# A change to a kernel

A Trainium2 kernel in raw Bass. Each change is traced through the code before it is run; then its result is given, and at the end why.

## The inputs

From the reference program:

~~~python
kernel_name = 'mk_recurrent_d1_jaxref_r8_0f5f28'
~~~

The reference program's inputs, by name, type and shape:

~~~text
L0_attn_hidden_states: float32 [2, 1024, 512]
L0_attn_Wqkv: float32 [1536, 512]
L0_attn_q_ln_w: float32 [512]
L0_attn_q_ln_b: float32 [512]
L0_attn_k_ln_w: float32 [512]
L0_attn_k_ln_b: float32 [512]
L0_attn_Wout: float32 [512, 512]
L0_ffn_gate_w: int32 [512, 1792]
L0_ffn_gate_z: int32 [4, 1792]
L0_ffn_gate_s: float32 [4, 1792]
L0_ffn_up_w: int32 [512, 1792]
L0_ffn_up_z: int32 [4, 1792]
L0_ffn_up_s: float32 [4, 1792]
L0_ffn_down_w: int32 [1792, 512]
L0_ffn_down_z: int32 [14, 512]
L0_ffn_down_s: float32 [14, 512]
~~~

## The kernel

This version passes the check below. Parts that the changes do not touch are left out, as marked.

~~~python
from collections import Counter
from contextlib import ExitStack
import concourse.bass as bass
from concourse import mybir
F32 = mybir.dt.float32
F32R = mybir.dt.float32r
BF16 = mybir.dt.bfloat16
I32 = mybir.dt.int32
ALU = mybir.AluOpType
ACT = mybir.ActivationFunctionType
AX = mybir.AxisListType
P = 128
BATCH, SEQ, D = 2, 1024, 512
HEADS, HD = 32, 16
INNER = 1792
TOK = BATCH * SEQ
TILES = TOK // P
KT = D // P
IT = INNER // P
GH = 4
GROUPS = HEADS // GH
NG = BATCH * GROUPS
QT = SEQ // P
VW = HD + 1
JOBS = 12
HALF = INNER // 2
NHALF = 2 * JOBS
CLIP = 8.0
EPS = 1e-5
SCALE = HD ** -0.5
ROWS_MAX = 108
ROWS = 111
SGU = 2 * KT * IT
DN = KT * IT
LNC = 4 * KT
def build(nc, x, wproj, lnw, w_all, z_all, s_all, ident_in, identb_in, tri_in, behind_in, qrows, krows, out):
    stk = nc.dram_tensor("stk", [2, BATCH, P, KT, 3, SEQ], BF16).ap()
    vscr = nc.dram_tensor("vscr", [BATCH, QT, P, GROUPS, GH * VW], F32).ap()
    x_t = x.rearrange("b (t p) d -> (b t) p d", p=P)
    out_t = out.rearrange("b (t p) d -> (b t) p d", p=P)
    with ExitStack() as ctx:
        def sem(name):
            return ctx.enter_context(nc.semaphore(name))
        def sb_in(c):
            return lambda name, shape, dt: c.enter_context(nc.sbuf_tensor(name, shape, dt))
        sb = sb_in(ctx)
        bank = [ctx.enter_context(nc.psum_tensor(f"bank{n}", [P, 512], F32)) for n in range(4)]
        pair = [ctx.enter_context(nc.psum_tensor(f"pair{n}", [P, 2, 512], F32)) for n in range(2)]
# ... lines 49 to 56 left out
        tri = sg0
        mx0 = sb("mx0", [P, GH, 4], F32)
        mx1 = sb("mx1", [P, 2, GH, 4], F32)
        s_sb = sb("s_sb", [P, 4, 512], F32)
        xin_c = sb("xin_c", [P, 4, D], F32)
        oin_v = sb("oin_v", [P, QT * GH * VW], F32)
        def as_slot(t, **sizes):
            flat = t[:, :, :].rearrange("p k s -> p (k s)").bitcast(BF16)
            return flat.rearrange("p (b j s) -> p b j s", j=GH, **sizes)
        qs, ks = [as_slot(s_sb, b=2)], [as_slot(xin_c, b=1)[:, 0]]
        vs = [oin_v[:, :].rearrange("p (t w) -> p t w", t=QT)]
        with ExitStack() as ca:
# ... lines 69 to 75 left out
            res = sa("res", [P, 2, D], F32)
            parts = [None, sa("parts1", [P, 2, KT, 3, 2 * P], BF16)]
            vst = sa("vst", [P, 2, HEADS, VW], F32)
            qk = sa("qk", [P, 2, D], F32)
# ... lines 80 to 94 left out
        with ExitStack() as cb:
            sbb = sb_in(cb)
            pr = [sbb(f"pr{n}", [P, GH, 512], F32) for n in range(3)]
            ot = sbb("ot", [P, 512], F32)
            zst = sbb("zst", [P, HALF], F32)
            sst = sbb("sst", [P, HALF], F32)
            qs.append(sbb("qs1", [P, 2, GH, 512], BF16))
            ks.append(sbb("ks1", [P, GH, SEQ], BF16))
            vs.append(sbb("vs1", [P, QT, GH * VW], F32))
            behind = sbb("behind", [P, P], BF16)
            dneg = sbb("dneg", [P, 16], F32)
            dres = sbb("dres", [P, 16], F32)
            d3 = sbb("d3", [P, 3, 16], BF16)
            dt_sb = [sbb(f"dt{n}", [48, P], BF16) for n in range(2)]
            rec = sbb("rec", [P, 2, 4, GH], F32)
        with ExitStack() as cc:
            sc = sb_in(cc)
            xc_hi = sc("xc_hi", [P, KT, 512], F32R)
            xc_lo = sc("xc_lo", [P, KT, 512], F32R)
            acc = [[sc(f"gate{n}", [P, 512], F32) for n in range(3)], [sc("up0", [P, 512], F32), sg0]]
            h_hi = [sc(f"h_hi{n}", [P, 512], F32R) for n in range(4)]
            h_lo = [sc(f"h_lo{n}", [P, 512], F32R) for n in range(4)]
            tmp = [oin_v[:, 0:512]] + [sc(f"tmp{n}", [P, 512], F32)[:, :] for n in (1, 2)]
            with ExitStack() as c1:
                yt = [sb_in(c1)(f"yt{n}", [P, 512], F32) for n in range(KT)]
            with ExitStack() as c2:
                of_hi, of_lo = zip(*[[sb_in(c2)(f"{name}{n}", [P, 512], F32R) for name in ("of_hi", "of_lo")] for n in (0, 1)])
        stk_in = [[sem(f"stk_in{n}_{b}") for b in range(2)] for n in range(2)]
        LOADS = (16 * 15, 16 * 14)
        def load_v(sp, i, s):
            sp.dma_start(vs[s][:, :, :], vscr[i // GROUPS, :, :, i % GROUPS, :].rearrange("t p w -> p t w"))\
              .then_inc(stk_in[s][0], 16)
        def load_half(eng, i, s, b, which):
            cols = slice(b * 512, (b + 1) * 512)
            p0 = (i % 2) * 64
            g = i % GROUPS
            src = stk[which, bass.ds(i // GROUPS, 1), bass.ds(p0, 64), bass.ds(g // 2, 1), :, :]\
                .rearrange("a (j c) k w s -> w c (a j) (k s)", j=GH)
            for r, both in enumerate(((0, 0), (1, 0), (2, 0), (0, 1), (1, 1), (0, 2))):
                rows = slice(r * HD, (r + 1) * HD)
                dst = (qs[s][rows, b, :, :], ks[s][rows, :, cols])[which]
                eng.dma_start(dst, src[both[which]][:, :, cols]).then_inc(stk_in[s][b], 16)
            extra, dst = ((qrows, qs[s][96:ROWS_MAX, b, :, :]), (krows, ks[s][96:ROWS, :, cols]))[which]
            eng.dma_start(dst, extra[bass.ds(g, 1), :, :, cols].rearrange("a p j s -> (a p) j s")).then_inc(stk_in[s][b], 16)
        def load(sp, i, s, b, values=True):
            load_half(sp, i, s, b, 0)
            load_half(sp, i, s, b, 1)
            if b == 0 and values:
                load_v(sp, i, s)
        m_full, m_free, mx1_done, tri_done = sem("m_full"), sem("m_free"), sem("mx1_done"), sem("tri_done")
        b_m, b_o = bank[0:3], bank[3]
        STEPS = [(qb, kt, max(0, (kt - 4 * qb) * P)) for qb in (1, 0) for kt in range(4 * qb + 4)]
        NSTEP = len(STEPS)
        FIRST = 8
        diag = [kt >= 4 * qb for qb, kt, _ in STEPS]
        def pieces(tiles):
            return [(qt, j, k0, min(512, (qt + 1) * P - k0))
                    for qt in tiles for j in range(GH) for k0 in range(0, (qt + 1) * P, 512)]
        EARLY = sorted(pieces(range(4, 8)), key=lambda pc: -pc[2])
        LATE = pieces(range(4))
        HEAD = 8
        OWN = LATE[HEAD:]
        HEAD_ORDER = LATE[:HEAD // 2] + EARLY + LATE[HEAD // 2:HEAD]
        PREP = len(HEAD_ORDER)
        PLACES = 3 * NSTEP
        PLAN = (
            "4u 5u 3", "4u", "6u",
            "5u 2", "3 2", "4u 3",
            "7u", "7u 3", "2 7u",
            "O0", "6u 4u", "2 6u",
            "5u", "6u 7u", "5 4",
            "6", "4 5", "D0 5",
            "6", "7 6", "5u",
            "4", "7", "5",
            "7 7", "4 6", "",
            "1", "O1 0", "0",
            "D1 1", "", "0",
            "", "1 1", "0",
        )
        assert len(PLAN) == PLACES
        heads_of = Counter()
        def item(token):
            if token[0] in "DO":
                return token
            j, qt = heads_of[token], int(token[0])
            heads_of[token] += 1
            k0 = 512 if token[-1] == "u" else 0
            return qt, j, k0, min(512, (qt + 1) * P - k0)
        plan = [[item(token) for token in row.split()] for row in PLAN]
        in_order = [x for row in plan for x in row]
        assert sorted(x for x in in_order if not isinstance(x, str)) == sorted(EARLY + LATE)
        place_of = {x: h // 3 for h, row in enumerate(plan) for x in row}
        of_kind = {name: [x for x in in_order if x in lot] for name, lot in
                   (("own", OWN), ("early", EARLY), ("head", LATE[:HEAD]),
                    ("upper", [x for x in EARLY if x[2]]), ("lower", [x for x in EARLY + LATE[:HEAD] if not x[2]]))}
        JOB_AT, JOB2_AT = 3, 8
        def present(x, i):
            if x == "O0":
                return i > 0
            if x in ("D0", "O1") or x in OWN:
                return True
            return i < NG - 1
        ring_of = [[x for x in in_order if present(x, i)] for i in range(NG)]
        ring_of[NG - 1].append("last O0")
        place_in = [{x: n for n, x in enumerate(r)} for r in ring_of]
        first_in = [PREP + sum(len(r) for r in ring_of[:i]) for i in range(NG)]
        def number(i, x):
            return first_in[i] + place_in[i][x]
        def ring_bank(i, x):
            return b_m[number(i, x) % 3]
        def take(dve, pc, b, n):
            qt, j, k0, w = pc
            src = b[:, 0:w]
            dst = mx0[:, j, qt:qt + 1] if qt < 4 else mx1[:, k0 // 512, j, qt - 4:qt - 3]
            dve.wait_ge(m_full, n + 1)
            if k0 + w == (qt + 1) * P:
                dve.tensor_tensor_reduce(out=src, in0=src, in1=tri[:, 512 - w:512], scale=1.0,
                                         scalar=-3.0e38, op0=ALU.add, op1=ALU.max, accum_out=dst).then_inc(m_free, 1)
            else:
                dve.tensor_reduce(dst, src, AX.X, ALU.max).then_inc(m_free, 1)
        def score(pe, s, pc, b, n, banks=3):
            qt, j, k0, w = pc
            if not (isinstance(n, int) and n < banks):
                pe.wait_ge(m_free, n - banks + 1)
            pe.matmul(b[:, 0:w], qs[s][0:ROWS_MAX, qt // 4, j, (qt % 4) * P:(qt % 4 + 1) * P],
                      ks[s][0:ROWS_MAX, j, k0:k0 + w], start=True, stop=True).then_inc(m_full, 1)
        def over_halves(dve, n):
            dve.wait_ge(m_free, n)
            dve.tensor_tensor(mx1[:, 0, :, :], mx1[:, 0, :, :], mx1[:, 1, :, :], ALU.max).then_inc(mx1_done, 1)
# ... lines 224 to 240 left out
        exp_done, pv_done = sem("exp_done"), sem("pv_done")
        d_chain, d_copied, d0_in, d1_in = sem("d_chain"), sem("d_copied"), sem("d0_in"), sem("d1_in")
        ot_done, rec_done, o_clear = sem("ot_done"), sem("rec_done"), sem("o_clear")
        z_in, z_conv, w_ready = sem("z_in"), sem("z_conv"), sem("w_ready")
        sdn_in = sem("sdn_in")
        LAST = TILES // 2 - 1
        W_COLS = slice(2 * D, 3 * D), slice(0, 2 * D)
# ... lines 248 to 250 left out
        A_COUNTS = {8: (0, 2, 0), 9: (0, 2, 0), 11: (2, 2, 2), 12: (2, 2, 2), 13: (2, 2, 3), 14: (2, 2, 3), 15: (2, 2, 2, 2, 2)}
# ... lines 252 to 257 left out
        FIRST_EARLY, LAST_EARLY = HEAD // 2, HEAD // 2 + len(EARLY) - 1
        def wo_parts(t):
            return {2: (0, 1), 3: (2, 3)}.get(t, ())
        def residual(dve, t, a):
            s, u = t // 2 % 2, t % 2
            dve.wait_ge(part_h, 2 * t + a + 1)
            if t > 0:
                dve.wait_ge(part_l, 2 * t - 1 + a)
            dve.tensor_tensor(res[:, a, :].rearrange("p (k s) -> p k s", k=KT), lnt[:, a, :].rearrange("p (k s) -> p k s", k=KT),
                              parts[s][:, a, :, 0, u * P:(u + 1) * P], ALU.subtract).then_inc(part_r, 1)
        def low(pool, t, a):
            s, u = t // 2 % 2, t % 2
            pool.wait_ge(part_m, 2 * t + a + 1)
            pool.tensor_tensor(parts[s][:, a, :, 2, u * P:(u + 1) * P], res[:, a, :].rearrange("p (k s) -> p k s", k=KT),
                               parts[s][:, a, :, 1, u * P:(u + 1) * P], ALU.subtract).then_inc(part_l, 1)
        def store_v(sp, t):
            sp.wait_ge(v_clip, t + 1)
            sp.dma_start(vscr[t // QT, t % QT], vst[:, t % 2, :, :].rearrange("p (g h) w -> p g (h w)", g=GROUPS))\
              .then_inc(v_out[t % 2], 16)
        def clip_v(pool, t):
            pool.wait_ge(v_copy, t + 1)
            v = vst[:, t % 2, :, 0:HD]
            pool.tensor_scalar(v, v, CLIP, -CLIP, ALU.min, ALU.max).then_inc(v_clip, 1)
        def store_parts(sp, c):
            sp.wait_ge(part_l, 4 * c + 4)
            for a in range(2):
                dst = stk[a, c // 4, :, :, :, (c % 4) * 2 * P:(c % 4 + 1) * 2 * P]
                sp.dma_start(dst.rearrange("p k w s -> p (k w) s"), parts[c % 2][:, a, :, :, :].rearrange("p k w s -> p (k w) s"))\
                  .then_inc(part_out[c % 2], 16)
        def pairs_stored(sp, pairs):
            for n in range(2):
                sp.wait_ge(part_out[n], 32 * ((pairs + 1 - n) // 2))
        def chain(pool, mx, n):
            pool.tensor_scalar(dneg[:, :], mx.rearrange("p j t -> p (j t)"), -1.0, None, ALU.mult).then_inc(d_chain, 1)
            pool.wait_ge(d_chain, 5 * n + 1)
            pool.tensor_copy(d3[:, 0, :], dneg[:, :]).then_inc(d_chain, 1)
            pool.wait_ge(d_chain, 5 * n + 2)
            pool.tensor_tensor(dres[:, :], dneg[:, :], d3[:, 0, :], ALU.subtract).then_inc(d_chain, 1)
            pool.wait_ge(d_chain, 5 * n + 3)
            pool.tensor_copy(d3[:, 1, :], dres[:, :]).then_inc(d_chain, 1)
            pool.wait_ge(d_chain, 5 * n + 4)
            pool.tensor_tensor(d3[:, 2, :], dres[:, :], d3[:, 1, :], ALU.subtract).then_inc(d_chain, 1)
        def trans_d(pe, n, to, done):
            pe.wait_ge(d_chain, 5 * n + 5)
            pe.transpose(to[0:48, 0:P // 2].bitcast(BF16), d3[:, :, :].rearrange("p a b -> p (a b)"), identb[:, :])\
              .then_inc(done, 1)
        def send_d(act, s, b, done):
            act.dma_start(qs[s][ROWS_MAX:ROWS, b, :, :].rearrange("a j (t c) -> a (j t) c", c=P), dt_sb[b][:, :])\
               .then_inc(done, 16)
        def send_d1(act, s, count, n, src):
            act.wait_ge(s_full[0], count)
            act.activation(dt_sb[1][:, :], src[0:48, 0:P // 2].bitcast(BF16), ACT.Copy).then_inc(d_copied, 1)
            act.wait_ge(d_copied, n)
            send_d(act, s, 1, d1_in)
        with nc.Block() as block:
            @block.sync
            def _(sp):
# ... lines 315 to 323 left out
                for t in range(TILES):
# ... lines 325 to 334 left out
                    elif t == 10:
# ... lines 336 to 338 left out
                        load(sp, 0, 0, 1)
                        sp.wait_ge(stk_in[0][0], LOADS[0] - 16)
                        load_v(sp, 0, 0)
                    elif t in (12, 13):
# ... lines 343 to 350 left out
            def _(pool):
# ... lines 352 to 354 left out
                def x_rs(t):
                    pool.wait_ge(x_mv, t + 1)
                    pool.tensor_scalar(vex[:, 0:1], mvx[:, t % 2, 1:2], EPS, None, ALU.add).then_inc(x_var, 1)
                    pool.wait_ge(x_var, t + 1)
                    pool.tensor_tensor(xrstd[:, t:t + 1], vex[:, 0:1], mhalf[:, :], ALU.pow).then_inc(x_rstd, 1)
                def qk_rs(t, a):
                    pool.wait_ge(qk_mv, 2 * t + a + 1)
                    pool.tensor_scalar(vex[:, 1 + a:2 + a], mvq[:, a, 1:2], EPS, None, ALU.add).then_inc(qk_var, 1)
                    pool.wait_ge(qk_var, 2 * t + a + 1)
                    pool.tensor_tensor(rsq[:, a:a + 1], vex[:, 1 + a:2 + a], mhalf[:, :], ALU.pow).then_inc(qk_rstd, 1)
# ... lines 365 to 389 left out
            def _(act):
                def x_hi(t):
                    act.wait_ge(xt_ps, t + 1)
                    if t > 1:
                        act.wait_ge(proj_k, t - 1)
                        act.wait_ge(proj_v, t - 1)
                    act.activation(xt_hi[:, t % 2, :, :].rearrange("p k s -> p (k s)"), b_xt[:, :], ACT.Copy)\
                       .then_inc(xhi_done, 1)
                def copy_v(t):
                    act.wait_ge(proj_v, t + 1)
                    if t > 1:
                        act.wait_ge(v_out[t % 2], 16 * (t // 2))
                    act.activation(vst[:, t % 2, :, 0:HD], b_v[:, :].rearrange("p (h d) -> p h d", h=HEADS), ACT.Copy)\
                       .then_inc(v_copy, 1)
                def affine(t, a):
                    act.wait_ge(qk_ps, 2 * t + a + 1)
                    if t > 0:
                        act.wait_ge(part_r, 2 * t - 1 + a)
                    for kt in range(KT):
                        at_w, at_b = (SGU + (2 * a + n) * KT + kt for n in range(2))
                        op = act.activation(lnt[:, a, kt * P:(kt + 1) * P], b_t[a][:, kt * P:(kt + 1) * P], ACT.Identity,
                                            bias=sgu[:, at_b:at_b + 1], scale=sgu[:, at_w:at_w + 1])
                    op.then_inc(aff_done, 1)
                def high(t, a):
                    s, u = t // 2 % 2, t % 2
                    act.wait_ge(aff_done, 2 * t + a + 1)
                    if t % 2 == 0 and t > 3:
                        act.wait_ge(part_out[s], 32 * (t // 4))
                    act.activation(parts[s][:, a, :, 0, u * P:(u + 1) * P], lnt[:, a, :].rearrange("p (k s) -> p k s", k=KT), ACT.Copy)\
                       .then_inc(part_h, 1)
                def mid(t, a):
                    s, u = t // 2 % 2, t % 2
                    act.wait_ge(part_r, 2 * t + a + 1)
                    act.activation(parts[s][:, a, :, 1, u * P:(u + 1) * P], res[:, a, :].rearrange("p (k s) -> p k s", k=KT), ACT.Copy)\
                       .then_inc(part_m, 1)
                for kt in range(KT):
                    act.wait_ge(raw_in[kt], 16)
                    for cols in W_COLS:
                        act.activation(wq_hi[:, kt, cols], raw_qkv[:, kt, cols], ACT.Copy).then_inc(whi_done, 1)
                    if kt == 1:
                        x_hi(0)
# ... lines 431 to 461 left out
                def x_stats(t):
                    dve.wait_ge(x_in[t % 2], 16 * (t // 2) + 16)
                    dve.bn_stats(st6x[:, :], xin[:, t % 2, :]).then_inc(x_stat, 1)
                def x_aggr(t):
                    dve.wait_ge(x_stat, t + 1)
                    dve.bn_aggr(mvx[:, t % 2, :], st6x[:, :]).then_inc(x_mv, 1)
                def keep_mean(t):
                    dve.wait_ge(x_mv, t + 1)
                    dve.tensor_copy(xmean[:, t:t + 1], mvx[:, t % 2, 0:1])
                def x_norm(t):
                    dve.wait_ge(x_rstd, t + 1)
                    if t > 0:
                        dve.wait_ge(xt_ps, t)
                    dve.tensor_scalar(xn[:, :], xin[:, t % 2, :], mvx[:, t % 2, 0:1], xrstd[:, t:t + 1],
                                      ALU.subtract, ALU.mult).then_inc(xn_done, 1)
                def x_lo(t):
                    dve.wait_ge(xhi_done, t + 1)
                    dve.tensor_tensor(xt_lo[:, t % 2, :, :].rearrange("p k s -> p (k s)"), b_xt[:, :],
                                      xt_hi[:, t % 2, :, :].rearrange("p k s -> p (k s)").bitcast(F32), ALU.subtract)\
                       .then_inc(xlo_done, 1)
                def clip(t, a):
                    dve.wait_ge((proj_q, proj_k)[a], t + 1)
                    if t > 0:
                        dve.wait_ge(qk_ps, 2 * t - 1 + a)
                    dve.tensor_scalar(qk[:, a, :], (b_q, b_k)[a][:, :], CLIP, -CLIP, ALU.min, ALU.max).then_inc(qk_clip, 1)
                def stats(t, a):
                    dve.wait_ge(qk_clip, 2 * t + a + 1)
                    dve.bn_stats(st6q[:, a, :], qk[:, a, :]).then_inc(qk_stat, 1)
                def aggr(t, a):
                    dve.wait_ge(qk_stat, 2 * t + a + 1)
                    dve.bn_aggr(mvq[:, a, :], st6q[:, a, :]).then_inc(qk_mv, 1)
                def norm(t, a):
                    dve.wait_ge(qk_mv, 2 * t + a + 1)
                    dve.wait_ge(qk_rstd, 2 * t + a + 1)
                    dve.tensor_scalar(qk[:, a, :], qk[:, a, :], mvq[:, a, 0:1], rsq[:, a:a + 1],
                                      ALU.subtract, ALU.mult).then_inc(qk_ln, 1)
                def maxima(t, place):
                    for n in a_plan.get((t, place), ()):
                        if n == 0:
                            dve.wait_ge(tri_done, 16)
                        take(dve, HEAD_ORDER[n], b_a[n % 2], n)
# ... lines 503 to 556 left out
            def _(pe):
                def x_trans(t):
                    pe.wait_ge(xn_done, t + 1)
                    if t > 0:
                        pe.wait_ge(xlo_done, t)
                    for kt in range(KT):
                        mm = pe.transpose(b_xt[:, kt * P:(kt + 1) * P], xn[:, kt * P:(kt + 1) * P], ident[:, :])
                    mm.then_inc(xt_ps, 1)
                def project(t, n):
# ... lines 566 to 570 left out
                    for kt in range(KT):
                        if t < 1:
                            pe.wait_ge(wlo_done, 2 * kt + (1 if n == 2 else 2))
                        for i, (l, r) in enumerate(((xt_lo, wq_hi), (xt_hi, wq_lo), (xt_hi, wq_hi))):
                            mm = pe.matmul(b[:, :], l[:, t % 2, kt, :], r[:, kt, cols],
                                           start=(kt == 0 and i == 0), stop=(kt == KT - 1 and i == 2))
                    mm.then_inc(done, 1)
                def qk_trans(t):
                    for a in range(2):
                        pe.wait_ge(qk_ln, 2 * t + a + 1)
                        if t > 0:
                            pe.wait_ge(aff_done, 2 * t - 1 + a)
                        elif a == 1:
                            pe.wait_ge(sgu_done, 1)
                        for kt in range(KT):
                            mm = pe.transpose(b_t[a][:, kt * P:(kt + 1) * P], qk[:, a, kt * P:(kt + 1) * P], ident[:, :])
                        mm.then_inc(qk_ps, 1)
                def maxima(t, place):
                    for n in a_plan.get((t, place), ()):
                        if n == 0:
                            pe.wait_ge(stk_in[0][0], LOADS[0] - 16)
                        if n == FIRST_EARLY:
                            pe.wait_ge(stk_in[0][1], LOADS[1])
                        score(pe, 0, HEAD_ORDER[n], b_a[n % 2], n, banks=2)
                pe.wait_ge(cst_in, 32)
# ... lines 596 to 621 left out
                maxima(t, 4)
                pe.wait_ge(stk_in[0][0], LOADS[0])
        xc_in, xn_vec, xuse_p = [sem(f"xc_in{n}") for n in range(4)], sem("xn_vec"), sem("xuse_p")
        def load_x(sp, b, u):
            sp.dma_start(xin_c[:, u, :], x_t[4 * b + u]).then_inc(xc_in[u], 16)
        Z_IN = (32, 64, 96)
        def half_of(ip, n):
            return (2 * ip, 2 * ip + 1, 2 * NHALF // 3 + ip)[n]
        def w_half(ip, n):
            return w_d[:, ip * HALF:(ip + 1) * HALF] if n == 2 else w_gu[:, (2 * ip + n) * HALF:(2 * ip + n + 1) * HALF]
        EXTRA = 1
        PV0 = 3
        def full(i, e, p):
            return NSTEP * i + e + 1 + (p == 0)
        def groups(body):
            for i in range(NG):
                body(i, i % 2, i // 2, None if i < NG - 2 else i == NG - 1)
        with nc.Block() as block:
            @block.sync
            def _(sp):
                def half_job(ip, n):
                    jj = half_of(ip, n)
                    if 3 * ip + n > 0:
                        sp.wait_ge(w_ready, 3 * ip + n)
                    sp.dma_start(zst[:, :].bitcast(I32), z_all[bass.ds(jj, 1), :].to_broadcast([P, HALF])).then_inc(z_in, 16)
                    sp.dma_start(sst[:, :].bitcast(I32), w_all[bass.ds(jj, 1)].rearrange("a p c -> (a p) c"))\
                      .then_inc(z_in, 16)
                store_v(sp, TILES - 1)
                half_job(0, 0)
                store_parts(sp, LAST)
                for n in range(2):
                    sp.wait_ge(v_out[n], 8 * TILES)
                pairs_stored(sp, LAST + 1)
                def body(i, s, ip, last):
                    if i > 0:
                        half_job(ip, s)
                    if last:
                        sp.wait_ge(pv_done, PV0 + NSTEP * i)
                        for u in range(4):
                            load_x(sp, 0, u)
                        sp.dma_start(oin_v[0:DN, 0:P], s_all[4 * KT:, :].rearrange("h (i p) -> (h i) p", p=P)).then_inc(sdn_in, 16)
                    if s == 1:
                        half_job(ip, 2)
                    if last is None:
                        sp.wait_ge(s_full[1], full(i, FIRST - 1, 1))
                        load_half(sp, i + 2, s, 1, 1)
                        sp.wait_ge(s_full[1], full(i, NSTEP - 1, 1))
                        load_half(sp, i + 2, s, 0, 1)
                        sp.wait_ge(pv_done, PV0 + NSTEP * i + NSTEP)
                        load_v(sp, i + 2, s)
                groups(body)
            @block.gpsimd
            def _(pool):
                pool.sem_inc(ot_done, EXTRA)
                pool.sem_inc(pv_done, PV0)
                def job(ip, n):
                    pool.wait_ge(z_conv, 3 * ip + n + 1)
                    pool.tensor_tensor(w_half(ip, n), sst[:, :], zst[:, :], ALU.subtract).then_inc(w_ready, 1)
                clip_v(pool, TILES - 1)
                t, half = TILES - 1, slice(P, 2 * P)
                for a in range(2):
                    pool.wait_ge(part_r, 2 * t + a + 1)
                    pool.tensor_copy(parts[1][:, a, :, 1, half], res[:, a, :].rearrange("p (k s) -> p k s", k=KT)).then_inc(part_m, 1)
                    low(pool, t, a)
                def body(i, s, ip, last):
                    pool.wait_ge(m_free, number(i, of_kind["own"][-1]) + 1)
                    if i == 0:
                        pool.wait_ge(s_full[0], 1)
                    else:
                        pool.wait_ge(m_full, number(i - 1, "D1") + 1)
                    chain(pool, mx0[:, :, :], 2 * i + 1)
                    job(ip, s)
                    if not last:
                        pool.wait_ge(mx1_done, i + 2)
                        pool.wait_ge(m_full, number(i, "D0") + 1)
                        chain(pool, mx1[:, 0, :, :], 2 * i + 2)
                    if s == 1:
                        job(ip, 2)
                groups(body)
            @block.scalar
            def _(act):
                def exps(i, e, p):
                    w = 512 - STEPS[e][2]
                    act.wait_ge(s_full[p], full(i, e, p))
                    act.wait_ge(pv_done, NSTEP * i + e + 1)
                    act.activation(pr[e % 3][:, 2 * p:2 * p + 2, 0:w], pair[p][:, :, 0:w], ACT.Exp, scale=SCALE)\
                       .then_inc(exp_done, 1)
                def copy_o(i, k):
                    act.wait_ge(pv_done, PV0 + NSTEP * i + (FIRST, NSTEP)[k])
                    act.activation(ot[:, :], b_o[:, :], ACT.Copy).then_inc(ot_done, 1)
                def convert(ip, n):
                    act.wait_ge(z_in, Z_IN[2] * ip + Z_IN[n])
                    act.activation(sst[:, :], sst[:, :].bitcast(I32), ACT.Copy)
                    act.activation(zst[:, :], zst[:, :].bitcast(I32), ACT.Copy).then_inc(z_conv, 1)
                def body(i, s, ip, last):
                    for e in range(NSTEP):
                        if e == place_of["D0"] + 2:
                            act.wait_ge(m_free, number(i, "D0") + 1)
                            send_d(act, s, 0, d0_in)
                        if e == place_of["D1"] + 1 and not last:
                            act.wait_ge(m_free, number(i, "D1") + 1)
                            send_d(act, 1 - s, 1, d1_in)
                        if e == JOB_AT:
                            convert(ip, s)
                        if e == JOB2_AT and s == 1:
                            convert(ip, 2)
                        exps(i, e, 0)
                        exps(i, e, 1)
                        if last is None and e in (FIRST - 1, NSTEP - 1):
                            load_half(act, i + 2, s, 1 if e < FIRST else 0, 0)
                        if e == 0 and i > 0:
                            copy_o(i - 1, 1)
                        if e == FIRST:
                            copy_o(i, 0)
                groups(body)
                copy_o(NG - 1, 1)
            @block.vector
            def _(dve):
                def normalise(i, k, n):
                    qb = 1 - k
                    dve.wait_ge(m_full, n + 1)
                    dve.wait_ge(part_out[1], 16 * (LAST + 1))
                    dve.wait_ge(v_out[1], 8 * TILES)
                    src = b_m[n % 3][:, :].rearrange("p (t j w) -> p t j w", t=4, j=GH)
                    dve.reciprocal(rec[:, k, :, :], src[:, :, :, HD]).then_inc(rec_done, 1)
                    dve.wait_ge(rec_done, 2 * i + k + 1)
                    dst = o_sb[:, bass.ds(i // GROUPS, 1), 4 * qb:4 * qb + 4, bass.ds((i % GROUPS) * GH * HD, GH * HD)]\
                        .rearrange("p a t (j d) -> p (a t) j d", j=GH)
                    dve.tensor_tensor(dst, src[:, :, :, 0:HD], rec[:, k, :, :].unsqueeze(3).to_broadcast([P, 4, GH, HD]),
                                      ALU.mult).then_inc(m_free, 1)
                def read(i, x):
                    n = number(i, x)
                    if x in ("D0", "D1"):
                        dve.wait_ge(m_full, n + 1)
                        dve.tensor_copy(dt_sb[int(x[1])][:, :], ring_bank(i, x)[0:48, 0:P // 2].bitcast(BF16)).then_inc(m_free, 1)
                    elif x == "O1":
                        normalise(i, 0, n)
                    elif x == "O0":
                        normalise(i - 1, 1, n)
                    else:
                        if x == of_kind["early"][0]:
                            dve.wait_ge(d_chain, 10 * i + 1)
# ... lines 764 to 769 left out
                for a in range(2):
                    residual(dve, TILES - 1, a)
                def body(i, s, ip, last):
                    for x in in_order:
                        if present(x, i):
                            read(i, x)
                groups(body)
                normalise(NG - 1, 1, number(NG - 1, "last O0"))
            @block.tensor
            def _(pe):
                def fill(i, s, x):
                    n = number(i, x)
                    if x in ("D0", "D1"):
                        pe.wait_ge(m_free, n - 2)
                        trans_d(pe, 2 * i + (1, 2)[int(x[1])], ring_bank(i, x), m_full)
                    elif x == "O1":
                        trans_o(i, 0, n)
                    elif x == "O0":
                        trans_o(i - 1, 1, n)
                    elif x in OWN:
                        score(pe, s, x, ring_bank(i, x), n)
                    else:
                        if x == of_kind["upper"][0]:
                            pe.wait_ge(stk_in[1 - s][1], LOADS[1] * (i // 2 + 1 + s))
                        if x == of_kind["lower"][0]:
                            pe.wait_ge(stk_in[1 - s][0], LOADS[0] * (i // 2 + 1 + s))
                        score(pe, 1 - s, x, ring_bank(i, x), n)
                def second(i, s, e, p):
                    qb, kt, c0 = STEPS[e]
                    if i > 0 or e > 0:
                        pe.wait_ge(exp_done, 2 * NSTEP * i + 2 * e - 1 + p)
                    for jj in range(2):
                        j = 2 * p + jj
                        mm = pe.matmul(pair[p][:, jj, 0:512 - c0], ks[s][0:ROWS, j, kt * P:(kt + 1) * P],
                                       qs[s][0:ROWS, qb, j, c0:512], start=True, stop=not diag[e])
                    if diag[e]:
                        for jj in range(2):
                            mm = pe.matmul(pair[p][:, jj, 0:P], identb[:, :], behind[:, :], start=False, stop=True)
                    mm.then_inc(s_full[p], 1)
                def pv(i, s, e):
                    qb, kt, c0 = STEPS[e]
                    pe.wait_ge(exp_done, 2 * NSTEP * i + 2 * e + 2)
                    if kt == 0:
                        pe.wait_ge(ot_done, EXTRA + 2 * i + 1 - qb)
                    for j in range(GH):
                        mm = pe.matmul(b_o[32 * j:32 * j + VW, c0:512], vs[s][:, kt, j * VW:(j + 1) * VW],
                                       pr[e % 3][:, j, 0:512 - c0], start=(kt == 0), stop=(kt == 4 * qb + 3),
                                       tile_position=(0, 32 * j))
                    mm.then_inc(pv_done, 1)
                def trans_o(i, k, n):
                    to = b_m[n % 3]
                    pe.wait_ge(m_free, n - 2)
                    pe.wait_ge(ot_done, EXTRA + 2 * i + k + 1)
                    for t in range(4):
                        mm = pe.transpose(to[:, t * P:(t + 1) * P], ot[:, t * P:(t + 1) * P], ident[:, :])
                    mm.then_inc(m_full, 1)
                pe.wait_ge(o_clear, 1)
                pe.wait_ge(mask_in, 16)
                def body(i, s, ip, last):
                    for e in range(NSTEP):
                        if e == 0:
# ... lines 831 to 847 left out
        def w_col(n, k, it):
            at = (n * KT + k) * INNER + it * P
            return w_gu[:, at:at + P]
        def scale_of(n, k, it):
            at = (n * KT + k) * IT + it
            return sgu[:, at:at + 1]
        def w_down(it, t):
            return w_d[:, it * D + t * P:it * D + (t + 1) * P]
        def scale_down(it, t):
            n = it * KT + t
            return sdn[n // 32][:, n % 32:n % 32 + 1]
        FIRST_DOWN, BY_COPY, BY_VECTOR = "first", "copy", "vector"
        def reader(it, t):
            if it == 0:
                return FIRST_DOWN
            return BY_VECTOR if it == IT - 1 or t == 3 else BY_COPY
        def count(kinds, b, it, t):
            per = [(m, u) for m in range(IT) for u in range(KT) if reader(m, u) in kinds]
            return b * len(per) + per.index((it, t)) + 1
# ... lines 867 to 876 left out
        NB = TOK // 512
        GB = [pair[n // 2][:, n % 2, :] for n in range(4)]
        NJ = 2 * KT
        def bank_read(eng, b, it, t):
            if reader(it, t) == BY_VECTOR:
                eng.wait_ge(dn_vec, count((BY_VECTOR,), b, it, t))
            else:
                eng.wait_ge(dn_copy, count((FIRST_DOWN, BY_COPY), b, it, t))
        def summed(eng, b, it, t):
            if reader(it, t) == BY_VECTOR:
                eng.wait_ge(dn_vec, count((BY_VECTOR,), b, it, t))
            elif reader(it, t) == BY_COPY:
                eng.wait_ge(dn_pool, count((BY_COPY,), b, it, t))
            else:
                eng.wait_ge(dn_copy, count((FIRST_DOWN, BY_COPY), b, it, t))
        def loads(b, again):
            if not again:
                return 32 * b if b else 16
            return 32 * b + 48 if b < NB - 1 else 32 * b + 32
        with nc.Block() as block:
            @block.sync
            def _(sp):
                def store(b, u):
                    if b == NB - 1 and u % 2:
                        sp.wait_ge(y_add, u // 2 + 1)
                    else:
                        sp.wait_ge(xuse_p, 4 * b + (u // 2 if b == NB - 1 else u) + 1)
                    sp.dma_start(out_t[4 * b + u], s_sb[:, u, :]).then_inc(o_stored[u], 16)
                for u in range(4):
# ... lines 906 to 919 left out
            def _(pool):
                def h_low(b, it):
                    n = IT * b + it
                    pool.wait_ge(hh_done, n + 1)
                    pool.tensor_tensor(h_lo[n % 4][:, :], acc[0][n % 3][:, :], h_hi[n % 4][:, :].bitcast(F32), ALU.subtract)\
                        .then_inc(hl_done, 1)
                def add_down(b, it, t):
                    if b < 0 or reader(it, t) != BY_COPY:
                        return
                    n = count((BY_COPY,), b, it, t) - 1
                    pool.wait_ge(dn_copy, count((FIRST_DOWN, BY_COPY), b, it, t))
                    summed(pool, b, it - 1, t)
                    pool.tensor_tensor(yt[t][:, :], yt[t][:, :], tmp[n % 3], ALU.add).then_inc(dn_pool, 1)
                def add_x(b, u):
                    last = b == NB - 1
                    if b < 0 or last and u % 2:
                        return
                    pool.wait_ge(y_mul, 4 * b + u + 1)
                    pool.wait_ge(xc_in[u], loads(b, True))
                    pool.tensor_tensor(s_sb[:, u, :], s_sb[:, u, :], xin_c[:, u, :], ALU.add).then_inc(xuse_p, 1)
                for b in range(NB):
# ... lines 941 to 968 left out
            def _(act):
                def copy(dst, src):
                    return act.activation(dst, src, ACT.Copy)
                def hi_o(b, u):
                    act.wait_ge(o_tr, 4 * b + u + 1)
                    copy(of_hi[u % 2][:, :], y[u][:, :]).then_inc(o_hi, 1)
                def hi_x(b, u):
                    act.wait_ge(xc_tr, 4 * b + u + 1)
                    copy(xc_hi[:, :, u * P:(u + 1) * P], pair[u // 2][:, u % 2, :].rearrange("p (k c) -> p k c", k=KT)).then_inc(xc_h, 1)
                def copy_s(b, u):
                    act.wait_ge(s_proj, 4 * b + u + 1)
                    if b > 0:
                        act.wait_ge(o_stored[u], 16 * b)
                    copy(s_sb[:, u, :], y[u][:, :]).then_inc(s_cp, 1)
                def first(b, it, n):
                    m = IT * b + it
                    if n == 0 and m > 2:
                        act.wait_ge(hl_done, m - 2)
                    if n == 1 and m > 1:
                        act.wait_ge(h_mul, m - 1)
                    act.wait_ge(gu_done, NJ * m + n + 1)
                    act.activation(acc[n][m % (3 - n)][:, :], GB[n], ACT.Copy, scale=scale_of(n, 0, it)).then_inc(ev_first, 1)
                def silu(b, it):
                    m = IT * b + it
                    act.wait_ge(ev_add, (NJ - 2) * m + NJ - 3)
                    act.activation(acc[0][m % 3][:, :], acc[0][m % 3][:, :], ACT.Silu).then_inc(silu_done, 1)
                def h_high(b, it):
                    m = IT * b + it
                    act.wait_ge(h_mul, m + 1)
                    if m > 3:
                        act.wait_ge(dn_done, KT * (m - 3))
                    copy(h_hi[m % 4][:, :], acc[0][m % 3][:, :]).then_inc(hh_done, 1)
                def copy_down(b, it, t):
                    if b < 0 or reader(it, t) == BY_VECTOR:
                        return
                    act.wait_ge(dn_done, KT * (IT * b + it) + t + 1)
                    if it == 0:
                        dst = yt[t][:, :]
                    else:
                        n = count((BY_COPY,), b, it, t) - 1
                        dst = tmp[n % 3]
                        if n > 2:
                            act.wait_ge(dn_pool, n - 2)
                    act.activation(dst, y[t][:, :], ACT.Copy, scale=scale_down(it, t)).then_inc(dn_copy, 1)
                def silu_y(b, u):
                    act.wait_ge(y_tr, 4 * b + u + 1)
                    act.activation(y[u][:, :], y[u][:, :], ACT.Silu).then_inc(y_silu, 1)
# ... lines 1016 to 1087 left out
            def _(dve):
                def norm(b, u):
                    t = 4 * b + u
                    dve.wait_ge(xc_in[u], loads(b, False))
                    dve.tensor_scalar(xin_c[:, u, :], xin_c[:, u, :], xmean[:, t:t + 1], xrstd[:, t:t + 1],
                                      ALU.subtract, ALU.mult).then_inc(xn_vec, 1)
                def lo_o(b, u):
                    dve.wait_ge(o_hi, 4 * b + u + 1)
                    dve.tensor_tensor(of_lo[u % 2][:, :], y[u][:, :], of_hi[u % 2][:, :].bitcast(F32), ALU.subtract).then_inc(o_lo, 1)
                def lo_x(b, u):
                    dve.wait_ge(xc_h, 4 * b + u + 1)
                    cols = slice(u * P, (u + 1) * P)
                    dve.tensor_tensor(xc_lo[:, :, cols], pair[u // 2][:, u % 2, :].rearrange("p (k c) -> p k c", k=KT),
                                      xc_hi[:, :, cols].bitcast(F32), ALU.subtract).then_inc(xc_l, 1)
                def add(b, it, j):
                    m, n, k = IT * b + it, j % 2, j // 2
                    dve.wait_ge(gu_done, NJ * m + j + 1)
                    if k == 1:
                        dve.wait_ge(ev_first, 2 * m + n + 1)
                    else:
                        dve.wait_ge(ev_add, (NJ - 2) * m + j - 3)
                    a = acc[n][m % (3 - n)][:, :]
                    dve.scalar_tensor_tensor(out=a, in0=GB[j % 4], scalar=scale_of(n, k, it), in1=a, op0=ALU.mult, op1=ALU.add)\
                       .then_inc(ev_add, 1)
                def adds(b, it, lo, hi):
                    for j in range(lo, hi + 1):
                        add(b, it, j)
                def gate(b, it):
                    m = IT * b + it
                    dve.wait_ge(silu_done, m + 1)
                    dve.wait_ge(ev_add, (NJ - 2) * (m + 1))
                    a = acc[0][m % 3][:, :]
                    dve.tensor_tensor(a, a, acc[1][m % 2][:, :], ALU.mult).then_inc(h_mul, 1)
                def sum_down(b, it, t):
                    if b < 0 or reader(it, t) != BY_VECTOR:
                        return
                    dve.wait_ge(dn_done, KT * (IT * b + it) + t + 1)
                    summed(dve, b, it - 1, t)
                    dve.scalar_tensor_tensor(out=yt[t][:, :], in0=y[t][:, :], scalar=scale_down(it, t), in1=yt[t][:, :],
                                             op0=ALU.mult, op1=ALU.add).then_inc(dn_vec, 1)
                def mul_y(b, u):
                    if b < 0:
                        return
                    dve.wait_ge(y_silu, 4 * b + u + 1)
                    dve.tensor_tensor(s_sb[:, u, :], y[u][:, :], s_sb[:, u, :], ALU.mult).then_inc(y_mul, 1)
# ... lines 1133 to 1185 left out
                for u in range(4):
                    mul_y(b, u)
                    if u % 2:
                        dve.wait_ge(y_mul, 4 * b + u + 1)
                        dve.wait_ge(xc_in[u], loads(b, True))
                        dve.tensor_tensor(s_sb[:, u, :], s_sb[:, u, :], xin_c[:, u, :], ALU.add).then_inc(y_add, 1)
            @block.tensor
            def _(pe):
                def trans_o(b, u):
                    if b > 0:
                        pe.wait_ge(y_mul, 4 * (b - 1) + u + 1)
                    elif u == 0:
                        pe.wait_ge(sdn_done, 2)
                    t = 4 * b + u
                    for k in range(KT):
                        mm = pe.transpose(y[u][:, k * P:(k + 1) * P], o_sb[:, t // QT, t % QT, k * P:(k + 1) * P], ident[:, :])
                    mm.then_inc(o_tr, 1)
                def trans_x(b, u):
                    pe.wait_ge(xn_vec, 4 * b + u + 1)
                    if b > 0:
                        pe.wait_ge(ev_add, (NJ - 2) * IT * b + u - 3)
                    for k in range(KT):
                        mm = pe.transpose(GB[u][:, k * P:(k + 1) * P], xin_c[:, u, k * P:(k + 1) * P], ident[:, :])
                    mm.then_inc(xc_tr, 1)
                def trans_y(b, u):
                    if b < 0:
                        return
                    if u == 0:
                        for t in range(KT):
                            summed(pe, b, IT - 1, t)
                    for t in range(KT):
                        mm = pe.transpose(y[u][:, t * P:(t + 1) * P], yt[t][:, u * P:(u + 1) * P], ident[:, :])
                    mm.then_inc(y_tr, 1)
                def s_project(b, u, half):
                    if half == 0:
                        pe.wait_ge(o_lo, 4 * b + u + 1)
                    hi, lo = of_hi[u % 2], of_lo[u % 2]
                    for k in (2 * half, 2 * half + 1):
                        cols = slice(k * P, (k + 1) * P)
                        for n, (l, r) in enumerate(((lo, wo_hi), (hi, wo_lo), (hi, wo_hi))):
                            mm = pe.matmul(y[u][:, :], l[:, cols], r[:, k, :], start=(k == 0 and n == 0), stop=(k == KT - 1 and n == 2))
                    if half == 1:
                        mm.then_inc(s_proj, 1)
                def gate_up(b, it, pair_of):
                    for j in (2 * pair_of, 2 * pair_of + 1):
# ... lines 1231 to 1241 left out
                        pe.matmul(GB[j % 4], w, xc_lo[:, k, :], start=True, stop=False)
                        pe.matmul(GB[j % 4], w, xc_hi[:, k, :], start=False, stop=True).then_inc(gu_done, 1)
                def down(b, it, t):
                    if b < 0:
                        return
                    n = IT * b + it
                    if t == 0:
                        pe.wait_ge(hl_done, n + 1)
                    if it == 0:
                        pe.wait_ge(s_cp, 4 * b + t + 1)
                    else:
                        bank_read(pe, b, it - 1, t)
                    pe.matmul(y[t][:, :], w_down(it, t), h_lo[n % 4][:, :], start=True, stop=False)
                    pe.matmul(y[t][:, :], w_down(it, t), h_hi[n % 4][:, :], start=False, stop=True).then_inc(dn_done, 1)
                for u in range(4):
                    trans_x(0, u)
# ... lines 1258 to 1327 left out
    def bits(a):
        return (np.ascontiguousarray(a, np.float32).view(np.uint32) >> 16).astype(np.uint16)
    def bf(a):
        u = np.ascontiguousarray(a, np.float32).view(np.uint32).astype(np.uint64)
        return ((u + 0x7FFF + ((u >> 16) & 1)) & 0xFFFF0000).astype(np.uint32).view(np.float32)
# ... lines 1333 to 1346 left out
        for i, part in enumerate((h[n], mid[n], low[n])):
# ... lines 1348 to 1353 left out
def kernel(L0_attn_hidden_states, L0_attn_Wqkv, L0_attn_q_ln_w, L0_attn_q_ln_b, L0_attn_k_ln_w, L0_attn_k_ln_b,
# ... lines 1355 to 1359 left out
    A = np.asarray
    def packed(gate, up, down, rows):
        d = A(down).reshape(IT, rows, D).transpose(1, 0, 2).reshape(rows, KT, INNER).transpose(1, 0, 2)
        return np.ascontiguousarray(np.concatenate([A(gate).reshape(KT, rows, INNER), A(up).reshape(KT, rows, INNER), d]))
# ... lines 1364 to 1376 left out
    for name, a in arrays.items():
        dt = BF16 if a.dtype == np.uint16 else mybir.dt.from_np(a.dtype)
        if a.dtype == np.uint16:
            aps[name] = nc.dram_tensor(f"in_{name}", a.shape, mybir.dt.from_np(a.dtype), kind="ExternalInput").ap().bitcast(BF16)
        else:
            aps[name] = nc.dram_tensor(f"in_{name}", a.shape, dt, kind="ExternalInput").ap()
    out = nc.dram_tensor("out", (BATCH, SEQ, D), F32, kind="ExternalOutput").ap()
# ... lines 1384 to 1388 left out
~~~

## The check

Each version is built for the chip and then run in the instruction-level simulator with its race detector on. The run must end, and the outputs must be finite and agree with the reference within bounds. A version can fail by a data race, a semaphore race, a deadlock, NaN or inf, wrong values, a read of memory that it has not written, or a refusal by the build. The simulator fills memory that was never written with NaN and refuses most reads of bytes that still belong to an earlier tile. The race detector takes semaphore waits and drains, with what follows from them, as order. Queue order serves between TensorE's matmuls and transposes, except in the row-tile case below; on another engine it does not order a compute instruction's write after an earlier compute instruction's read, whatever the distance. It also counts as data races, when nothing orders them, two engines on one PSUM bank and 32-partition quadrant, reads included; two matmuls from different row tiles of one tiling mode into one bank and quadrant; and two Pool instructions in which different Q7 cores both read or both write the same 16 partitions, the cores being counted from each operand's start partition. A wait on an engine's compute instruction covers its earlier compute instructions. Most reads of SBUF or PSUM bytes last written under another tensor's name are refused, padding included.

## Change 1, to the kernel above

~~~diff
--- before.py
+++ after.py
@@ -124,21 +124,20 @@
         def load_v(sp, i, s):
             sp.dma_start(vs[s][:, :, :], vscr[i // GROUPS, :, :, i % GROUPS, :].rearrange("t p w -> p t w"))\
               .then_inc(stk_in[s][0], 16)
-        def load_half(eng, i, s, b, which):
+        def load(sp, i, s, b, values=True):
             cols = slice(b * 512, (b + 1) * 512)
             p0 = (i % 2) * 64
-            g = i % GROUPS
-            src = stk[which, bass.ds(i // GROUPS, 1), bass.ds(p0, 64), bass.ds(g // 2, 1), :, :]\
-                .rearrange("a (j c) k w s -> w c (a j) (k s)", j=GH)
             for r, both in enumerate(((0, 0), (1, 0), (2, 0), (0, 1), (1, 1), (0, 2))):
                 rows = slice(r * HD, (r + 1) * HD)
-                dst = (qs[s][rows, b, :, :], ks[s][rows, :, cols])[which]
-                eng.dma_start(dst, src[both[which]][:, :, cols]).then_inc(stk_in[s][b], 16)
-            extra, dst = ((qrows, qs[s][96:ROWS_MAX, b, :, :]), (krows, ks[s][96:ROWS, :, cols]))[which]
-            eng.dma_start(dst, extra[bass.ds(g, 1), :, :, cols].rearrange("a p j s -> (a p) j s")).then_inc(stk_in[s][b], 16)
-        def load(sp, i, s, b, values=True):
-            load_half(sp, i, s, b, 0)
-            load_half(sp, i, s, b, 1)
+                src = stk[:, bass.ds(i // GROUPS, 1), bass.ds(p0, 64), bass.ds((i % GROUPS) // 2, 1), :, :]
+                for a, dst in enumerate((qs[s][rows, b, :, :], ks[s][rows, :, cols])):
+                    part = src[a].rearrange("a (j c) k w s -> w c (a j) (k s)", j=GH)[both[a]]
+                    sp.dma_start(dst, part[:, :, cols]).then_inc(stk_in[s][b], 16)
+            g = i % GROUPS
+            sp.dma_start(qs[s][96:ROWS_MAX, b, :, :], qrows[bass.ds(g, 1), :, :, cols].rearrange("a p j s -> (a p) j s"))\
+              .then_inc(stk_in[s][b], 16)
+            sp.dma_start(ks[s][96:ROWS, :, cols], krows[bass.ds(g, 1), :, :, cols].rearrange("a p j s -> (a p) j s"))\
+              .then_inc(stk_in[s][b], 16)
             if b == 0 and values:
                 load_v(sp, i, s)
         m_full, m_free, mx1_done, tri_done = sem("m_full"), sem("m_free"), sem("mx1_done"), sem("tri_done")
@@ -158,18 +157,18 @@
         PREP = len(HEAD_ORDER)
         PLACES = 3 * NSTEP
         PLAN = (
-            "4u 5u 3", "4u", "6u",
-            "5u 2", "3 2", "4u 3",
-            "7u", "7u 3", "2 7u",
-            "O0", "6u 4u", "2 6u",
-            "5u", "6u 7u", "5 4",
-            "6", "4 5", "D0 5",
-            "6", "7 6", "5u",
-            "4", "7", "5",
-            "7 7", "4 6", "",
-            "1", "O1 0", "0",
-            "D1 1", "", "0",
-            "", "1 1", "0",
+            "2 2", "2", "4u",
+            "2 6u", "3 3", "5u 7u",
+            "3 7u", "6u", "5u 5u",
+            "4", "3 7 4", "6u 4u",
+            "4u", "4 4 6", "7",
+            "D0 6", "5 7u", "6u",
+            "5", "7u 7", "5 6",
+            "", "", "4u 7",
+            "5u 5", "6", "O0",
+            "", "", "D1",
+            "1", "", "0 1",
+            "", "O1", "0 0 1 1 0",
         )
         assert len(PLAN) == PLACES
         heads_of = Counter()
@@ -664,9 +663,9 @@
                         half_job(ip, 2)
                     if last is None:
                         sp.wait_ge(s_full[1], full(i, FIRST - 1, 1))
-                        load_half(sp, i + 2, s, 1, 1)
+                        load(sp, i + 2, s, 1)
                         sp.wait_ge(s_full[1], full(i, NSTEP - 1, 1))
-                        load_half(sp, i + 2, s, 0, 1)
+                        load(sp, i + 2, s, 0, values=False)
                         sp.wait_ge(pv_done, PV0 + NSTEP * i + NSTEP)
                         load_v(sp, i + 2, s)
                 groups(body)
@@ -707,6 +706,8 @@
                     act.activation(pr[e % 3][:, 2 * p:2 * p + 2, 0:w], pair[p][:, :, 0:w], ACT.Exp, scale=SCALE)\
                        .then_inc(exp_done, 1)
                 def copy_o(i, k):
+                    if k == 0 and i > 0:
+                        act.wait_ge(m_full, number(i, "O0") + 1)
                     act.wait_ge(pv_done, PV0 + NSTEP * i + (FIRST, NSTEP)[k])
                     act.activation(ot[:, :], b_o[:, :], ACT.Copy).then_inc(ot_done, 1)
                 def convert(ip, n):
@@ -727,8 +728,6 @@
                             convert(ip, 2)
                         exps(i, e, 0)
                         exps(i, e, 1)
-                        if last is None and e in (FIRST - 1, NSTEP - 1):
-                            load_half(act, i + 2, s, 1 if e < FIRST else 0, 0)
                         if e == 0 and i > 0:
                             copy_o(i - 1, 1)
                         if e == FIRST:
~~~

### Trace

**Step 1. Inventory.**
- Hunk 1: `load_half` is folded into `load(sp, i, s, b, values)`. It touches qs, ks, stk, qrows, krows and stk_in.
- Hunk 2: `PLAN` is reordered, so ring numbers, the banks from `b_m[number % 3]`, and the positions of D0, D1, O0 and O1 move.
- Hunk 3: SP issues both the q and k loads for group i+2.
- Hunk 4: `copy_o(i, 0)` gains a wait on m_full for O0 when i > 0.
- Hunk 5: the ACT loads in the loop are removed.

**Step 2. Load counts.** Could stk_in fall short of LOADS? Six row blocks times two tensors give 12 DMAs, and the two extras make 14, or 16*14 for b=1. With b=0, load_v makes 15. In the loop, `values=False` is followed by a separate `load_v`, so 15 again. `src[a]` drops the leading axis and leaves the view that `stk[which, ...]` gave. Destinations are unchanged: rows 0:96 in blocks of 16, then 96:108 and 96:111. Counts and shapes agree.

**Step 3. Slot release.** Do the q loads on SP overwrite live reads? Block 1 goes out after `s_full[1] >= full(i, 7, 1)` = 12i+8. Steps 0..7 are qb=1; steps 8..11 use qb=0 with kt 0..3, so they read only block 0 of qs and ks columns below 512. Block 0 goes out after 12i+12, once step 11 is done. The p=0 matmuls of each step are covered if they precede p=1 on PE; that call order is left out, and the passing code leaned on the same threshold for its k load. Row 35, `"0 0 1 1 0"`, scores slot 1-s, not s. send_d writes rows 108:111, while q loads stop at 108. No overlap follows from the printed lines.

**Step 4. PLAN contents.** There are 36 rows for 3*12 places. The 2s stand in rows 0, 0, 1, 3; the 3s in 4, 4, 6, 10; 4u in 2, 11, 12, 23; 5u in 5, 8, 8, 24; 6u in 3, 7, 11, 17; 7u in 5, 6, 16, 19. The lower 4s are in 9, 10, 13, 13; 5s in 16, 18, 20, 24; 6s in 13, 15, 20, 25; 7s in 10, 14, 19, 23; 1s in 30, 32, 35, 35; 0s in 32, 35, 35, 35. Each has four, 48 in all, plus D0, D1, O0 and O1. Both asserts hold.

**Step 5. mx0.** LATE[:8] is qt 0 and 1, so OWN is qt 2 and 3. OWN now ends at row 10, and `own[-1]` gates the chain by m_free. D0 at row 15 comes after it. Can a head take for i+1 overwrite mx0 before the chain reads it? The first head is row 30. DVE has by then read D0, whose m_full follows `d_chain >= 5n+5`. OWN takes of the next body come later still. This hazard is ordered through D0.

**Step 6. mx1.** First early is now "4u" in row 2, and DVE waits `d_chain >= 10*i + 1`, the first operation of chain 2i, which is the mx1 reader of body i-1. For i=0 this is 1, for i=1 it is 11. The last early is "6" in row 25, before D1 in row 29. Pool waits `mx1_done >= i+2`; where `read` calls over_halves is left out. The order early, then D1, is as that code needs.

**Step 7. D sends.** `place_of["D0"]` is 15//3 = 5, so ACT sends at e=7, before the qb=0 steps beginning at 8. `place_of["D1"]` is 29//3 = 9, sent at e=10. Both values equal the old ones (17//3, 27//3). D1's chain needs `m_full >= D0+1`, already met by row 15. The chain of body i+1 waits for D1 of body i, so d3 is not overwritten under the transpose. No cycle is visible.

**Step 8. Own items first.** Body 0 begins with "2 2" at number 40, on slot 0. Are the bytes there? The first PE block waited for `stk_in[0][0]` at LOADS[0]. The bank is 40 % 3 = 1, as for any first item, and score waits `m_free >= 38`. "4u" in row 2 is the first upper and waits on the other slot's block 1. "4" in row 9 is the first lower and waits for 15 block-0 DMAs, including load_v, which needs the previous body's pv 11. A next-body place 3 is well beyond that pv if its lag is one or two steps; the calls are in the left-out part of PE's body.

**Step 9. O0 against ot.** O0 is row 26, place 8, and reads the ot written by copy_o(i-1, 1). copy_o(i, 0) comes after exps(i, 8), and its pv_done wait covers only pv through 7, which may no longer cover the transpose. Is it a race? The new `act.wait_ge(m_full, number(i, "O0") + 1)` waits for the last transpose of O0, and matmuls complete in program order. At i=0 O0 is absent and the wait is skipped; at NG-1 it is present. The write after read is closed.

**Step 10. Does that wait make a cycle?** pv(i, 8) has kt=0 and waits ot_done 2i+2, meaning copy_o(i, 0), which now waits for O0. A cycle needs pv(i, 8) issued on PE before row 26. O0 itself needs ot_done 2i+1, met at e=0, and m_free n-2, from DVE reads of rows up to 25, which do not wait on ACT in the printed lines. second(i, 9) would need exps(i, 8), which precede the copy. pv(i, 8) needs both exps of step 8. The three pr buffers and `exps` waiting for pv through e-3 allow a lag of a step or more, which places pv 8 after row 26. The exact call is left out, so this remains the chief uncertainty.

**Step 11. O1 against ot.** O1 moves to row 34, place 11. The next writer, copy_o(i, 1), waits `PV0 + NSTEP*i + NSTEP`, that is pv 11 done. pv 11 needs exps(i, 11), so with any lag it is issued after row 34, and a wait on it covers earlier PE work. It also follows exps(i+1, 0, 1). No unordered pair is shown.

**Step 12. normalise.** rec_done waits are 2i for (i-1, 1) and 2i+1 for (i, 0). O0 at row 26 precedes O1 at row 34, so the counts still match. A rewrite of rec[:, k] comes after `m_full >= n+1`, whose transpose waited `m_free >= n-2`; the previous use of that k is many items back, except at the last O0, where it is two items back and the rec_done wait of the O1 between them orders it. Ordered.

**Step 13. Other queues.** For odd i, SP's half_job(ip, 2) waits w_ready from job(ip, 1), which needs OWN through row 10 and convert at e=3. convert(ip, 2) is at e=8, before copy_o(i, 0), and nothing it needs lies beyond row 10. More DMAs on SP only cost issue time.

**Step 14. Weighing.** No fault was met. The riskiest new access is copy_o(i, 0) writing ot while O0, now at place 8, reads it; the added m_full wait closes it. The remaining danger is a hang if pv(i, 8) were issued before row 26, which the pipeline depth speaks against. The version is expected to pass.

Verdict before the run: it passes the check (chance of passing: 86 in 100).

### Result

The version passed the check. It also gave the right result on a Trainium2 chip.

## Why change 1 passed

A near version failed with a data race:

~~~text
RaceCondition: Single-core race (core 0)
WRITE(ot) without proper synchronization with prior op READ(ot) which is PE instruction #1122, but this WRITE is only synchronized with PE instructions through #1121.
Prior Instruction I-7286 :  PE Matmult wait:S[ot_done]>=3 out=[dt.float32@bank0_set:[[512, 128], [1, 128]]] in=[dt.float32@ident_set:[[128, 128], [1, 128]], dt.float32@ot_set:[[512, 128], [1, 128]]] start_tensor_calc=True stop_tensor_calc=True is_transpose=True tile_size=(128, 128) tile_position=(0, 0) 
[cut]
~~~

From that version to this one (the hunks that bear on the fault; 3 others are left out):

~~~diff
--- before.py
+++ after.py
@@ -708,4 +707,6 @@
                        .then_inc(exp_done, 1)
                 def copy_o(i, k):
+                    if k == 0 and i > 0:
+                        act.wait_ge(m_full, number(i, "O0") + 1)
                     act.wait_ge(pv_done, PV0 + NSTEP * i + (FIRST, NSTEP)[k])
                     act.activation(ot[:, :], b_o[:, :], ACT.Copy).then_inc(ot_done, 1)
~~~

In body 1, O0 transposes `ot` after group 0's second copy. With "O0" in row 26 of `PLAN` (place 8), `copy_o(1, 0)` may rewrite `ot` while those transposes read it. Its old wait, `PV0 + NSTEP * i + (FIRST, NSTEP)[k]`, covers PE only through pv 7 of the body.

The near version, so far as its printed hunks show, has this plan but lacks `act.wait_ge(m_full, number(i, "O0") + 1)`. Its message names a PE transpose with `S[ot_done]>=3`, which is `EXTRA + 2*0 + 1 + 1`, so `trans_o(0, 1, n)`. Its number is 91 + 41 = 132, and 132 % 3 = 0 gives the printed bank0. The writer is `copy_o(1, 0)`: the added lines act only on `copy_o` with `k == 0` and `i > 0`, and with them the run passes. It was ordered only through #1121, the instruction just before the first of O0's four transposes.

The rule is the checker's, seen in the message: ACT's write needs a semaphore path from PE's read. The added wait gives one, because m_full rises on the last of the four transposes and, by the Trainium skill's tensor engine page, matmuls complete in program order. In the kernel before the change O0 stood in row 9, place 3, so the pv 7 wait already covered it.

The wait closes no cycle in this run: the version ended, and was right on the chip too.

The trace in hindsight. The forecast was right. Step 9 decided it: the pv 7 wait no longer covers O0 and the m_full wait does, as the near run confirms.

Step 7 is false at "27//3 = 9" and "Both values equal the old ones": old D1 stood in row 30, place 10, sent at e=11; now it is row 29, place 9, sent at e=10. Step 8 is false at "as for any first item": body 2 starts at 91 + 52 = 143, and 143 % 3 = 2.

Steps 3, 6, 8, 10 and 11 rested on left-out lines or an assumed PE lag. The result settles step 10's doubt, since no hang occurred, and shows no race in step 11's O1 placement.

To carry over. When a plan moves a PE read of a shared buffer later, recompute which PE instruction the next writer's wait really covers, then check that any added wait does not depend on work that itself waits for that writer.
